# Embedding lookup, three-layer compressed interaction network and a dense head

A Trainium2 kernel in raw Bass, and a series of changes to it. Each change is traced through the code, then its result is given.

The pool engine gathers embeddings for eight blocks of 128 examples, the tensor engine transposes them, and the sync engine stores them as rows in DRAM and reloads them per chunk into `x_self`, `x_shift` and `x_pair`. For each of 32 chunks of 512 columns the vector engine forms pairwise products in jobs of up to four tiles, and the tensor engine contracts them with the weights of three layers into three PSUM banks. A native job passes through the two-slot ring `z_nat`; a split job passes through `z_raw`, `z_hi` and `z_lo`, where the scalar engine copies the high part, the vector engine subtracts it, and three matmuls combine the parts. Counting semaphores with a computed index per job, from `place` and `count`, order the engines, and the last chunk omits the layer 0 jobs that would belong to a following chunk. ReLU results are summed on the pool engine, and a three-layer head on the tensor and scalar engines produces the output.

## The inputs

The reference program's inputs, by name, type and shape:

~~~text
dense_ctx: float32 [1024, 16]
ids: int32 [1024, 39]
tbl_0: float32 [1000, 16]
tbl_1: float32 [12500, 16]
tbl_2: float32 [1250, 16]
tbl_3: float32 [125000, 16]
tbl_4: float32 [12500, 16]
tbl_5: float32 [1250, 16]
tbl_6: float32 [1250, 16]
tbl_7: float32 [125000, 16]
tbl_8: float32 [1000, 16]
tbl_9: float32 [1000, 16]
tbl_10: float32 [12500, 16]
tbl_11: float32 [1000, 16]
tbl_12: float32 [1250, 16]
tbl_13: float32 [1000, 16]
tbl_14: float32 [125000, 16]
tbl_15: float32 [1250, 16]
tbl_16: float32 [125000, 16]
tbl_17: float32 [125000, 16]
tbl_18: float32 [1250, 16]
tbl_19: float32 [125000, 16]
tbl_20: float32 [1250, 16]
tbl_21: float32 [1250, 16]
tbl_22: float32 [1250, 16]
tbl_23: float32 [12500, 16]
tbl_24: float32 [125000, 16]
tbl_25: float32 [125000, 16]
tbl_26: float32 [1250, 16]
tbl_27: float32 [1250, 16]
tbl_28: float32 [12500, 16]
tbl_29: float32 [12500, 16]
tbl_30: float32 [1000, 16]
tbl_31: float32 [125000, 16]
tbl_32: float32 [12500, 16]
tbl_33: float32 [1000, 16]
tbl_34: float32 [1250, 16]
tbl_35: float32 [12500, 16]
tbl_36: float32 [1250, 16]
tbl_37: float32 [1250, 16]
tbl_38: float32 [125000, 16]
W_top1: float32 [272, 512]
b_top1: float32 [512]
W_top2: float32 [512, 256]
b_top2: float32 [256]
W_top3: float32 [256, 1]
L0_rec_W0: float32 [1521, 128]
L0_rec_W1: float32 [2496, 128]
L0_rec_W2: float32 [2496, 128]
L0_rec_b0: float32 [128]
L0_rec_b1: float32 [128]
L0_rec_b2: float32 [128]
~~~

## The kernel

This version passes the check below.

~~~python
from contextlib import ExitStack
import concourse.bass as bass
from concourse import mybir
F32 = mybir.dt.float32
F32R = mybir.dt.float32r
I32 = mybir.dt.int32
U32 = mybir.dt.uint32
ALU = mybir.AluOpType
ACT = mybir.ActivationFunctionType
P = 128
B, F, D = 1024, 39, 16
L, H = 128, 64
DENSE = 16
COLS = B * D
BLOCKS = B // P
CH = 512
DPC = CH // P
QS = D // DPC
CHUNKS = BLOCKS * QS
SHIFTS = (F + 1) // 2
SPT = P // F
P0 = SPT * F
T0 = -(-SHIFTS // SPT)
T1 = -(-F // 2)
XROWS = 2 * T0 * SPT + F
XROWS = F + SPT * T0
GT = 4
M1, M2 = 512, 256
class Job:
    def __init__(self, layer, t0, n, split):
        self.layer, self.t0, self.n, self.split = layer, t0, n, split
        self.parts = P0 if layer == 0 else P
SPLIT = {(0, 0), (1, 1), (1, 3), (2, 1), (2, 3), (2, 2)}
def layer_jobs(layer):
    tiles = T0 if layer == 0 else T1
    return [Job(layer, t, min(GT, tiles - t), (layer, t // GT) in SPLIT) for t in range(0, tiles, GT)]
NATIVE_RING, SPLIT_RING = 2, 2
def plan():
    first, chunk = layer_jobs(0), layer_jobs(1) + layer_jobs(0) + layer_jobs(2)
    start = {}
    for kind in (False, True):
        start[kind] = 0
        for j in first:
            if j.split == kind:
                j.n_before = start[kind]
                start[kind] += 1
    per = {}
    for kind in (False, True):
        per[kind] = 0
        for j in chunk:
            if j.split == kind:
                j.n_before = start[kind] + per[kind]
                per[kind] += 1
    assert per[False] % NATIVE_RING == 0 and per[True] % SPLIT_RING == 0
    return first, chunk, per
def cin_tower(nc, ids, tables, dense_t, w_top1, b_top1, w_top2, b_top2, w_top3,
              w0a, w0b, w1, w2, b0, b1, b2, out):
    first_jobs, chunk_jobs, PER = plan()
    n1, n0 = len(layer_jobs(1)), len(layer_jobs(0))
    jobs1, jobs0, jobs2 = chunk_jobs[:n1], chunk_jobs[n1:n1 + n0], chunk_jobs[n1 + n0:]
    x_dram = nc.dram_tensor("x_rows", (XROWS, COLS), F32, kind="Internal").ap()
    with ExitStack() as ctx:
        def sb(name, shape, dt=F32):
            return ctx.enter_context(nc.sbuf_tensor(name, shape, dt))
        def pb(name):
            return ctx.enter_context(nc.psum_tensor(name, [P, CH], F32))
        def sem(name):
            return ctx.enter_context(nc.semaphore(name))
        ids_all = sb("ids_all", [P, BLOCKS * F], I32)
        ids_now = sb("ids_now", [P, F], I32)
        emb = sb("emb", [P, F * D])
        x_t = sb("x_t", [F, D * P])
        ident = sb("ident", [P, P])
        x_self = sb("x_self", [P0, CH])
        x_shift = sb("x_shift", [P0, T0, CH])
        x_pair = sb("x_pair", [P, T1, CH])
        h1 = sb("h1", [P, CH])
        h2 = sb("h2", [P, CH])
        z_nat = [sb(f"z_nat{i}", [P, GT, CH]) for i in range(NATIVE_RING)]
        z_raw = [sb(f"z_raw{i}", [P, GT, CH]) for i in range(SPLIT_RING)]
        z_hi = [sb(f"z_hi{i}", [P, GT, CH], F32R) for i in range(SPLIT_RING)]
        z_lo = [sb(f"z_lo{i}", [P, GT, CH], F32R) for i in range(SPLIT_RING)]
        r01 = sb("r01", [P, CH])
        r2 = sb("r2", [P, CH])
        acc01 = sb("acc01", [P, CH])
        acc2 = sb("acc2", [P, CH])
        half = sb("half", [P, 2, CH // 2])
        sum01 = sb("sum01", [P, B])
        sum2 = sb("sum2", [P, B])
        dense = sb("dense", [DENSE, B])
        bias = [sb(f"bias{i}", [P, 1]) for i in range(3)]
        w0_sb = sb("w0_sb", [P0, T0, L])
        w_sb = [w0_sb, sb("w1_sb", [P, T1, L]), sb("w2_sb", [P, T1, L])]
        slot = {}
        for j in layer_jobs(0) + layer_jobs(1) + layer_jobs(2):
            if j.split:
                for t in range(j.t0, j.t0 + j.n):
                    slot[j.layer, t] = len(slot)
        w_hi = sb("w_hi", [P, len(slot), L], F32R)
        w_lo = sb("w_lo", [P, len(slot), L], F32R)
        wt1 = x_pair[:, 0:3, :]
        wt2 = x_pair[:, 3:5, :].rearrange("p a (k n) -> p (a k) n", n=M2)
        wt3 = x_pair[:, 5, 0:M2 // P]
        bt1 = x_pair[:, 6, 0:M1 // P]
        bt2 = x_pair[:, 6, 8:8 + M2 // P]
        hid1 = [z_nat[0], z_nat[1]]
        hid2 = [z_raw[0], z_raw[1]]
        y_sb = x_pair[0:1, 7:9, :].rearrange("p a n -> p (a n)")
        ps = [pb("ps_layer0"), pb("ps_layer1"), pb("ps_layer2")]
        ps_t = [pb("ps_t0"), pb("ps_t1")]
        ps_m = [pb("ps_m0"), pb("ps_m1")]
        ids_in = sem("ids_in")
        small_in = sem("small_in")
        w0_in = sem("w0_in")
        w_in = sem("w_in")
        w0_made = sem("w0_made")
        w_hi_made = sem("w_hi_made")
        w_split_made = sem("w_split_made")
        ident_zero = sem("ident_zero")
        ident_made = sem("ident_made")
        ids_copied = sem("ids_copied")
        emb_in = sem("emb_in")
        t_made = sem("t_made")
        t_copied = sem("t_copied")
        x_stored = sem("x_stored")
        x_self_in = sem("x_self_in")
        x_pair_in = [sem(f"x_pair_in{g}") for g in range(n1)]
        nat_made = sem("nat_made")
        nat_used = sem("nat_used")
        raw_made = sem("raw_made")
        hi_made = sem("hi_made")
        lo_made = sem("lo_made")
        pair_used = sem("pair_used")
        h_made = [sem("h1_made"), sem("h2_made")]
        ps0_free = sem("ps0_free")
        r01_made = sem("r01_made")
        r01_used = sem("r01_used")
        r2_made = sem("r2_made")
        r2_used = sem("r2_used")
        folded = sem("folded")
        top_in = sem("top_in")
        ps_m_made = sem("ps_m_made")
        ps_m_read = sem("ps_m_read")
        out_stored = sem("out_stored")
        ps_free = [ps0_free, r01_made, r2_made]
        passed = {nc.sync: sem("sp_passed"), nc.gpsimd: sem("pool_passed"), nc.tensor: sem("pe_passed")}
        def place(job, c):
            absent = job.layer == 2 and type(c) is int and c == CHUNKS - 1
            return job.n_before - absent * sum(j.split == job.split for j in jobs0)
        def count(job, c):
            return place(job, c) + 1 if c is None else c * PER[job.split] + place(job, c) + 1
        def wait_made(eng, job, c):
            wait_apart(eng, raw_made if job.split else nat_made, count(job, c))
        def wait_used(eng, job, c):
            ring = SPLIT_RING if job.split else NATIVE_RING
            eng.wait_ge(pair_used if job.split else nat_used, count(job, c) + ring)
        def wait_apart(eng, s, value):
            eng.wait_ge(s, value)
            eng.sem_inc(passed[eng], 1)
        def blocks(eng, body):
            with eng.Fori(0, BLOCKS - 1) as i:
                body(i, False)
            body(BLOCKS - 1, True)
        def x_cols(row0, dims, c):
            return bass.AP(x_dram.tensor, c * CH + row0 * COLS,
                           [[s * COLS, n] for s, n in dims] + [[1, CH]])
        block = ctx.enter_context(nc.Block())
        @block.sync
        def _(sp):
            sp.dma_start(ids_all[:].rearrange("p (a f) -> p a f", f=F),
                         ids.rearrange("(a p) f -> p a f", p=P)).then_inc(ids_in, 16)
            sp.dma_start(w0_sb[:], w0a).then_inc(w0_in, 16)
            sp.dma_start(z_raw[0][0:P0].rearrange("p a n -> p (a n)")[:, 0:T0 * L],
                         w0b.rearrange("p t l -> p (t l)")).then_inc(w0_in, 16)
            for w, dst in ((w1, w_sb[1]), (w2, w_sb[2])):
                full = F // 2
                sp.dma_start(dst[:, 0:full, :],
                             w[0:full * P, :].rearrange("(t p) l -> p t l", p=P)).then_inc(w_in, 16)
                sp.dma_start(dst[0:H, full, :], w[full * P:F * H, :]).then_inc(w_in, 16)
            for i, b in enumerate((b0, b1, b2)):
                sp.dma_start(bias[i][:], b.rearrange("(p o) -> p o", o=1)).then_inc(small_in, 16)
            sp.dma_start(dense[:], dense_t).then_inc(small_in, 16)
            def store_x(i):
                wait_apart(sp, t_copied, QS * (i + 1))
                cols = bass.AP(x_dram.tensor, i * (D * P), [[COLS, F], [1, D * P]])
                again = bass.AP(x_dram.tensor, i * (D * P) + F * COLS, [[COLS, XROWS - F], [1, D * P]])
                sp.dma_start(cols, x_t[:]).then_inc(x_stored, 16)
                sp.dma_start(again, x_t[0:XROWS - F, :]).then_inc(x_stored, 16)
            def load_shift(c):
                for j in range(SPT):
                    rows = slice(j * F, (j + 1) * F)
                    sp.dma_start(x_self[rows], x_cols(0, [[1, F]], c)).then_inc(x_self_in, 16)
                    sp.dma_start(x_shift[rows], x_cols(j, [[1, F], [SPT, T0]], c)).then_inc(x_self_in, 16)
            def load_pair(g, c):
                t = g * GT
                for odd in range(2):
                    sp.dma_start(x_pair[odd * H:(odd + 1) * H, t:t + GT, :],
                                 x_cols(2 * t + odd, [[0, H], [2, GT]], c)).then_inc(x_pair_in[g], 16)
            store_x(0)
            sp.wait_ge(x_stored, 32)
            load_shift(0)
            for g in range(n1):
                load_pair(g, 0)
            for j in first_jobs:
                wait_made(sp, j, None)
            def body(i, last):
                for q in range(QS):
                    c = i * QS + q
                    end = last and q == QS - 1
                    if q == QS - 1 and not last:
                        wait_apart(sp, x_stored, 32 * (i + 2))
                    if not end:
                        load_shift(c + 1)
                    if q == 2 and not last:
                        store_x(i + 1)
                    if not end:
                        for g, j in enumerate(jobs2):
                            wait_made(sp, j, c)
                            if g == 0:
                                for j0 in jobs0:
                                    wait_made(sp, j0, c)
                            load_pair(g, c + 1)
            blocks(sp, body)
            wait_made(sp, jobs2[-1], CHUNKS - 1)
            wait_made(sp, jobs2[-2], CHUNKS - 1)
            for k in range(2):
                sp.dma_start(wt1[:, k, :], w_top1[k * P:(k + 1) * P, :]).then_inc(top_in, 16)
            sp.dma_start(wt1[0:DENSE, 2, :], w_top1[2 * P:, :]).then_inc(top_in, 16)
            sp.dma_start(wt2, w_top2.rearrange("(k p) n -> p k n", p=P)).then_inc(top_in, 16)
            sp.dma_start(wt3, w_top3).then_inc(top_in, 16)
            sp.dma_start(bt1, b_top1).then_inc(top_in, 16)
            sp.dma_start(bt2, b_top2).then_inc(top_in, 16)
            sp.wait_ge(ps_m_read, 2 * (M1 + M2) // P + 2)
            sp.dma_start(out.rearrange("b o -> o b"), y_sb).then_inc(out_stored, 16)
            sp.wait_ge(out_stored, 16)
        @block.gpsimd
        def _(pool):
            nc.gpsimd.memset(ident[:], 0.0).then_inc(ident_zero, 1)
            pool.wait_ge(ident_zero, 1)
            nc.gpsimd.affine_select(out=ident[:], in_=ident[:], compare_op=ALU.not_equal, fill=1.0, base=0,
                                    pattern=[[-1, P]], channel_multiplier=1).then_inc(ident_made, 1)
            pool.sem_inc(r01_used, 1)
            pool.sem_inc(r2_used, 1)
            pool.wait_ge(ids_in, 16)
            def next_ids(i):
                if not (type(i) is int and i == 0):
                    wait_apart(pool, emb_in, 16 * F * i)
                nc.gpsimd.tensor_copy(ids_now[:], ids_all[:, bass.ds(i * F, F)]).then_inc(ids_copied, 1)
                wait_apart(pool, ids_copied, i + 1)
            def gather(f0, f1):
                for f in range(f0, f1):
                    nc.gpsimd.indirect_dma_start(
                        out=emb[:, f * D:(f + 1) * D], out_offset=None, in_=tables[f],
                        in_offset=bass.IndirectOffsetOnAxis(ap=ids_now[:, f:f + 1].bitcast(U32), axis=0),
                    ).then_inc(emb_in, 16)
            next_ids(0)
            gather(0, F)
            pool.wait_ge(t_made, QS)
            next_ids(1)
            gather(0, F // 2)
            def add(acc, r, q, made, used, c):
                wait_apart(pool, made, c + 2)
                if q == 0:
                    nc.gpsimd.tensor_copy(acc[:], r[:]).then_inc(used, 1)
                else:
                    nc.gpsimd.tensor_tensor(acc[:], acc[:], r[:], ALU.add).then_inc(used, 1)
                wait_apart(pool, used, c + 2)
            def body(i, last):
                for q in range(QS):
                    c = i * QS + q
                    add(acc01, r01, q, r01_made, r01_used, c)
                    if not last:
                        if q == 0:
                            gather(F // 2, F)
                        if q == 2:
                            wait_apart(pool, t_made, QS * (i + 2))
                    add(acc2, r2, q, r2_made, r2_used, c)
                for n, (acc, total) in enumerate(((acc01, sum01), (acc2, sum2))):
                    nc.gpsimd.tensor_tensor(half[:, n, :], acc[:, 0:CH // 2], acc[:, CH // 2:CH],
                                            ALU.add).then_inc(folded, 1)
                pool.wait_ge(folded, 4 * i + 2)
                for n, (acc, total) in enumerate(((acc01, sum01), (acc2, sum2))):
                    nc.gpsimd.tensor_tensor(total[:, bass.ds(i * P, P)], half[:, n, 0:P], half[:, n, P:2 * P],
                                            ALU.add).then_inc(folded, 1)
            with pool.Fori(0, BLOCKS - 2) as i:
                body(i, False)
                next_ids(i + 2)
                gather(0, F // 2)
            body(BLOCKS - 2, False)
            body(BLOCKS - 1, True)
        @block.scalar
        def _(act):
            for free in ps_free:
                act.sem_inc(free, 1)
            act.wait_ge(w0_made, 2)
            act.wait_ge(w_in, 64)
            for (layer, t), s in slot.items():
                rows = P0 if layer == 0 else P
                last_w = nc.scalar.activation(w_hi[0:rows, s, :], w_sb[layer][0:rows, t, :], ACT.Copy)
            last_w.then_inc(w_hi_made, 1)
            act.wait_ge(small_in, 64)
            def copy_x(i):
                if type(i) is not int:
                    act.wait_ge(x_stored, 32 * i)
                for k in range(QS):
                    act.wait_ge(t_made, QS * i + k + 1)
                    nc.scalar.activation(x_t[:, k * CH:(k + 1) * CH], ps_t[k % 2][0:F, :],
                                         ACT.Copy).then_inc(t_copied, 1)
            def split_hi(job, c):
                if job.split:
                    n = count(job, c)
                    act.wait_ge(raw_made, n)
                    act.wait_ge(pair_used, n)
                    k = place(job, c) % SPLIT_RING
                    nc.scalar.activation(z_hi[k][0:job.parts, 0:job.n, :], z_raw[k][0:job.parts, 0:job.n, :],
                                         ACT.Copy).then_inc(hi_made, 1)
            def relu_h(layer, h, last_job, c):
                wait_used(act, last_job, c)
                nc.scalar.activation(h[0:H, :], ps[layer][0:H, :], ACT.Relu, bias=bias[layer][0:H, :])
                nc.scalar.activation(h[H:P, :], ps[layer][0:H, :], ACT.Relu,
                                     bias=bias[layer][0:H, :]).then_inc(h_made[layer], 1)
            def relu_direct0(c):
                act.wait_ge(r01_used, c + 1)
                nc.scalar.activation(r01[0:H, :], ps[0][H:P, :], ACT.Relu,
                                     bias=bias[0][H:P, :]).then_inc(ps_free[0], 1)
            def relu2(c):
                wait_used(act, jobs2[-1], c)
                act.wait_ge(r2_used, c + 1)
                nc.scalar.activation(r2[:], ps[2][:], ACT.Relu, bias=bias[2][:]).then_inc(r2_made, 1)
            copy_x(0)
            for j in first_jobs:
                split_hi(j, None)
            relu_h(0, h1, first_jobs[-1], None)
            def body(i, last):
                for q in range(QS):
                    c = i * QS + q
                    end = last and q == QS - 1
                    relu_direct0(c)
                    for j in jobs1:
                        split_hi(j, c)
                    if not end:
                        for j in jobs0:
                            split_hi(j, c)
                    relu_h(1, h2, jobs1[-1], c)
                    nc.scalar.activation(r01[H:P, :], ps[1][H:P, :], ACT.Relu,
                                         bias=bias[1][H:P, :]).then_inc(r01_made, 1)
                    for g, j in enumerate(jobs2):
                        split_hi(j, c)
                        if g == 2 and not end:
                            relu_h(0, h1, jobs0[-1], c)
                    relu2(c)
                    if q == 1 and not last:
                        copy_x(i + 1)
            blocks(act, body)
            act.wait_ge(top_in, 7 * 16)
            n = 0
            for hid, b, ms in ((hid1, bt1, M1 // P), (hid2, bt2, M2 // P)):
                for half_b in range(2):
                    for m in range(ms):
                        act.wait_ge(ps_m_made, n + 1)
                        nc.scalar.activation(hid[half_b][:, m, :], ps_m[n % 2][:], ACT.Relu,
                                             bias=b[:, m:m + 1]).then_inc(ps_m_read, 1)
                        n += 1
            for half_b in range(2):
                act.wait_ge(ps_m_made, n + 1)
                nc.scalar.activation(y_sb[:, half_b * CH:(half_b + 1) * CH], ps_m[n % 2][0:1, :],
                                     ACT.Copy).then_inc(ps_m_read, 1)
                n += 1
        @block.vector
        def _(dve):
            dve.sem_inc(lo_made, SPLIT_RING)
            nc.vector.memset(w_sb[1][H:P, T1 - 1, :], 0.0)
            nc.vector.memset(w_sb[2][H:P, T1 - 1, :], 0.0).then_inc(w0_made, 1)
            dve.wait_ge(w0_in, 32)
            nc.vector.tensor_tensor(w0_sb[:].rearrange("p t l -> p (t l)"), w0_sb[:].rearrange("p t l -> p (t l)"),
                                    z_raw[0][0:P0].rearrange("p a n -> p (a n)")[:, 0:T0 * L],
                                    ALU.add).then_inc(w0_made, 1)
            dve.wait_ge(w_hi_made, 1)
            for (layer, t), s in slot.items():
                rows = P0 if layer == 0 else P
                last_w = nc.vector.tensor_tensor(w_lo[0:rows, s, :], w_sb[layer][0:rows, t, :],
                                                 w_hi[0:rows, s, :].bitcast(F32), ALU.subtract)
            last_w.then_inc(w_split_made, 1)
            def product(job, c, x, h):
                n = count(job, c)
                k = place(job, c)
                if job.split:
                    dst, made = z_raw[k % SPLIT_RING], raw_made
                    dve.wait_ge(lo_made, n)
                else:
                    dst, made = z_nat[k % NATIVE_RING], nat_made
                    dve.wait_ge(nat_used, n)
                rows = job.parts
                nc.vector.tensor_tensor(dst[0:rows, 0:job.n, :], x,
                                        h.rearrange("p (o n) -> p o n", o=1).broadcast_to([rows, job.n, CH]),
                                        ALU.mult).then_inc(made, 1)
            def split_lo(job, c):
                dve.wait_ge(hi_made, count(job, c))
                k = place(job, c) % SPLIT_RING
                rows = job.parts
                nc.vector.tensor_tensor(z_lo[k][0:rows, 0:job.n, :], z_raw[k][0:rows, 0:job.n, :],
                                        z_hi[k][0:rows, 0:job.n, :].bitcast(F32),
                                        ALU.subtract).then_inc(lo_made, 1)
            def layer(jobs, c, chunk_of_x, h, wait_x):
                pending = None
                for g, j in enumerate(jobs):
                    wait_x(g)
                    x = x_shift[:, j.t0:j.t0 + j.n, :] if j.layer == 0 else x_pair[:, j.t0:j.t0 + j.n, :]
                    product(j, c, x, h)
                    if pending is not None:
                        split_lo(pending, c)
                    pending = j if j.split else None
                if pending is not None:
                    split_lo(pending, c)
            def layer0(jobs, c, chunk):
                def wait_x(g):
                    if g == 0:
                        dve.wait_ge(x_self_in, 2 * SPT * 16 * (chunk + 1))
                layer(jobs, c, chunk, x_self[:], wait_x)
            layer0(first_jobs, None, 0)
            def body(i, last):
                for q in range(QS):
                    c = i * QS + q
                    dve.wait_ge(h_made[0], c + 1)
                    layer(jobs1, c, c, h1[:], lambda g: dve.wait_ge(x_pair_in[g], 32 * (c + 1)))
                    if not (last and q == QS - 1):
                        layer0(jobs0, c, c + 1)
                    dve.wait_ge(h_made[1], c + 1)
                    layer(jobs2, c, c, h2[:], lambda g: None)
            blocks(dve, body)
        @block.tensor
        def _(pe):
            pe.sem_inc(nat_used, NATIVE_RING)
            pe.sem_inc(pair_used, SPLIT_RING)
            pe.wait_ge(ident_made, 1)
            def transposes(i):
                wait_apart(pe, emb_in, 16 * F * (i + 1))
                rows = emb[:].rearrange("p (f d) -> p d f", d=D)
                for k in range(QS):
                    n = QS * i + k
                    if not (type(n) is int and n < 2):
                        wait_apart(pe, t_copied, n - 1)
                    for d in range(DPC):
                        last_t = nc.tensor.transpose(ps_t[k % 2][0:F, d * P:(d + 1) * P],
                                                     rows[:, k * DPC + d, :], ident[:])
                    last_t.then_inc(t_made, 1)
            def contract(jobs, c, bank, free):
                pe.wait_ge(ps_free[bank], free)
                for j in jobs:
                    rows = j.parts
                    n = count(j, c)
                    first, last = j is jobs[0], j is jobs[-1]
                    if j.split:
                        pe.wait_ge(lo_made, n + SPLIT_RING)
                        k = place(j, c) % SPLIT_RING
                        for t in range(j.n):
                            s = slot[j.layer, j.t0 + t]
                            for p, (w, z) in enumerate(((w_hi, z_hi), (w_lo, z_hi), (w_hi, z_lo))):
                                mm = nc.tensor.matmul(ps[bank][:], w[0:rows, s, :], z[k][0:rows, t, :],
                                                      start=first and t == 0 and p == 0,
                                                      stop=last and t == j.n - 1 and p == 2)
                        mm.then_inc(pair_used, 1)
                    else:
                        pe.wait_ge(nat_made, n)
                        k = place(j, c) % NATIVE_RING
                        for t in range(j.n):
                            mm = nc.tensor.matmul(ps[bank][:], w_sb[j.layer][0:rows, j.t0 + t, :],
                                                  z_nat[k][0:rows, t, :],
                                                  start=first and t == 0, stop=last and t == j.n - 1)
                        mm.then_inc(nat_used, 1)
            transposes(0)
            pe.wait_ge(w0_made, 2)
            pe.wait_ge(w_split_made, 1)
            contract(first_jobs, None, 0, 1)
            pe.wait_ge(w_in, 64)
            def body(i, last):
                for q in range(QS):
                    c = i * QS + q
                    contract(jobs1, c, 1, c + 1)
                    if not (last and q == QS - 1):
                        contract(jobs0, c, 0, c + 2)
                    contract(jobs2, c, 2, c + 1)
                    if q == 1 and not last:
                        transposes(i + 1)
            blocks(pe, body)
            pe.wait_ge(top_in, 7 * 16)
            pe.wait_ge(folded, 4 * BLOCKS)
            n = 0
            for half_b in range(2):
                cols = slice(half_b * CH, (half_b + 1) * CH)
                for m in range(M1 // P):
                    if n >= 2:
                        pe.wait_ge(ps_m_read, n - 1)
                    for k, (w, z) in enumerate(((wt1[:, 0], sum01), (wt1[:, 1], sum2), (wt1[0:DENSE, 2], dense))):
                        mm = nc.tensor.matmul(ps_m[n % 2][:], w[:, m * P:(m + 1) * P], z[:, cols],
                                              start=k == 0, stop=k == 2)
                    mm.then_inc(ps_m_made, 1)
                    n += 1
            for half_b in range(2):
                for m in range(M2 // P):
                    pe.wait_ge(ps_m_read, max(n - 1, (half_b + 1) * (M1 // P)))
                    for k in range(M1 // P):
                        mm = nc.tensor.matmul(ps_m[n % 2][:], wt2[:, k, m * P:(m + 1) * P], hid1[half_b][:, k, :],
                                              start=k == 0, stop=k == M1 // P - 1)
                    mm.then_inc(ps_m_made, 1)
                    n += 1
            for half_b in range(2):
                pe.wait_ge(ps_m_read, max(n - 1, 2 * M1 // P + (half_b + 1) * (M2 // P)))
                for k in range(M2 // P):
                    mm = nc.tensor.matmul(ps_m[n % 2][0:1, :], wt3[:, k:k + 1], hid2[half_b][:, k, :],
                                          start=k == 0, stop=k == M2 // P - 1)
                mm.then_inc(ps_m_made, 1)
                n += 1
def pair_rows():
    import numpy as np
    a = np.full((T0, SPT, F), -1)
    b = np.full((T0, SPT, F), -1)
    for t in range(T0):
        for j in range(SPT):
            s = t * SPT + j
            if s < SHIFTS:
                for f in range(F):
                    g = (f + s) % F
                    a[t, j, f] = f * F + g
                    if s:
                        b[t, j, f] = g * F + f
    return a, b
def kernel(**inputs):
    import numpy as np
    import concourse.bacc as bacc
    from concourse.bass_utils import run_bass_kernel_spmd
    nc = bacc.Bacc("TRN2", target_bir_lowering=False, num_devices=1)
    arrays = {}
    def give(name, a):
        a = np.ascontiguousarray(a)
        arrays[name] = a
        return nc.dram_tensor(name, a.shape, mybir.dt.from_np(a.dtype), kind="ExternalInput").ap()
    w0 = np.asarray(inputs["L0_rec_W0"])
    w0 = np.concatenate([w0, np.zeros((1, L), w0.dtype)])
    pairs = [w0[rows].transpose(1, 2, 0, 3).reshape(P0, T0, L) for rows in pair_rows()]
    args = [
        give("ids", np.asarray(inputs["ids"])),
        [give(f"tbl_{f}", np.asarray(inputs[f"tbl_{f}"])) for f in range(F)],
        give("dense_t", np.asarray(inputs["dense_ctx"]).T),
        give("w_top1", np.asarray(inputs["W_top1"])),
        give("b_top1", np.asarray(inputs["b_top1"]).reshape(M1 // P, P).T),
        give("w_top2", np.asarray(inputs["W_top2"])),
        give("b_top2", np.asarray(inputs["b_top2"]).reshape(M2 // P, P).T),
        give("w_top3", np.asarray(inputs["W_top3"]).reshape(M2 // P, P).T),
        give("w0a", pairs[0]),
        give("w0b", pairs[1]),
        give("w1", np.asarray(inputs["L0_rec_W1"])),
        give("w2", np.asarray(inputs["L0_rec_W2"])),
        give("b0", np.asarray(inputs["L0_rec_b0"])),
        give("b1", np.asarray(inputs["L0_rec_b1"])),
        give("b2", np.asarray(inputs["L0_rec_b2"])),
    ]
    out = nc.dram_tensor("y", (B, 1), F32, kind="ExternalOutput").ap()
    cin_tower(nc, *args, out)
    r = run_bass_kernel_spmd(nc, [arrays], core_ids=[0])
    return r.results[0]["y"]
~~~

## The check

Each version is built for the chip and then run in the instruction-level simulator with its race detector on. The run must end, and the outputs must be finite and agree with the reference within bounds. A version can fail by a data race (a PSUM bank conflict among them), a semaphore race, a deadlock, NaN or inf, wrong values, a read of memory that it has not written, or a refusal by the build. The simulator fills memory that was never written with NaN and refuses most reads of bytes that still belong to an earlier tile.

## Change 1, to the kernel above

~~~diff
--- before.py
+++ after.py
@@ -30,7 +30,7 @@
     def __init__(self, layer, t0, n, split):
         self.layer, self.t0, self.n, self.split = layer, t0, n, split
         self.parts = P0 if layer == 0 else P
-SPLIT = {(0, 0), (1, 1), (1, 3), (2, 1), (2, 3), (2, 2)}
+SPLIT = {(1, 1), (1, 3), (2, 1), (2, 3)}
 def layer_jobs(layer):
     tiles = T0 if layer == 0 else T1
     return [Job(layer, t, min(GT, tiles - t), (layer, t // GT) in SPLIT) for t in range(0, tiles, GT)]
~~~

The change takes `(0, 0)` and `(2, 2)` out of `SPLIT`, so those two jobs use the native fp32 path instead of the split one. Two things are to be checked: whether the `z_nat` and `z_raw` ring positions from `place` agree with `count` in every chunk, the last included, and whether `relu_h(0, ...)` at `g == 2` overwrites `h1` only after its last reader.

`first_jobs` is now two native jobs, so `start` is 2 native and 0 split, and `PER` is 8 and 4, both even. `place` modulo 2 therefore equals `count` minus one modulo 2, and successive jobs of a kind alternate slots. In chunk 31 `place` subtracts 2 from native `jobs2` and 0 from split ones. `(2, 0)`, `(2, 2)`, `(2, 4)` get 254, 255, 256, behind `(1, 4)` at 253; `(2, 1)` and `(2, 3)` get 127 and 128. The increments total 2 + 248 + 6 = 256 and 128. Product n waits for `nat_used` or `lo_made` of n, each starting at 2, so job n − 2 has been read from its slot.

`h1` is read by the `jobs1` products of chunk c, the last being `(1, 4)`, native number 8c + 5. `relu_h(0, ...)` waits for `nat_used` 8c + 9, that is 8c + 7 contractions, the last that of `(0, 1)`. That contraction waited for `nat_made` 8c + 7, raised after `(1, 4)` on the vector engine. Its bank wait needs `relu_direct0(c)`, and the contractions before it need the `split_hi` calls of `jobs1`; both stand earlier on the scalar engine, so the wait is met and `h1` is free.

Verdict: it passes the check.

Result: the version passed the check.

## Change 2, on top of change 1

~~~diff
--- before.py
+++ after.py
@@ -35,6 +35,7 @@
     tiles = T0 if layer == 0 else T1
     return [Job(layer, t, min(GT, tiles - t), (layer, t // GT) in SPLIT) for t in range(0, tiles, GT)]
 NATIVE_RING, SPLIT_RING = 2, 2
+EARLY = 1
 def plan():
     first, chunk = layer_jobs(0), layer_jobs(1) + layer_jobs(0) + layer_jobs(2)
     start = {}
@@ -327,10 +328,13 @@
                 wait_used(act, jobs2[-1], c)
                 act.wait_ge(r2_used, c + 1)
                 nc.scalar.activation(r2[:], ps[2][:], ACT.Relu, bias=bias[2][:]).then_inc(r2_made, 1)
+            early = [j for j in jobs1 if j.split][:EARLY]
             copy_x(0)
             for j in first_jobs:
                 split_hi(j, None)
             relu_h(0, h1, first_jobs[-1], None)
+            for j in early:
+                split_hi(j, 0)
             def body(i, last):
                 for q in range(QS):
                     c = i * QS + q
@@ -348,6 +352,9 @@
                         split_hi(j, c)
                         if g == 2 and not end:
                             relu_h(0, h1, jobs0[-1], c)
+                    if not end:
+                        for j in early:
+                            split_hi(j, c + 1)
                     relu2(c)
                     if q == 1 and not last:
                         copy_x(i + 1)
~~~

The change adds `EARLY` and calls `split_hi` for the first split job of `jobs1` ahead of its chunk, leaving the loop over `jobs1` as it was. Two things are to be checked: whether `hi_made` rises exactly once per split job, so that `split_lo` waits for the right `z_hi`, and whether no `z_hi` slot is written while `split_lo` or a matmul may read it.

`early` holds job `(1, 1)`, which in chunk 0 has count 1 and slot `z_hi[0]`. `split_hi(j, 0)` copies it ahead of `body`, and the unchanged loop `for j in jobs1:` copies it again in chunk 0. Both copies carry `.then_inc(hi_made, 1)`, so `hi_made` reaches 2 with one job split. `split_lo` of `(1, 3)` waits for exactly 2, so it can read `z_hi[1]` before any copy has filled it. That fault would harm a chip too.

The second copy waits for `raw_made` 1 and `pair_used` 1. The first copy already waited for the same `raw_made`, and `pair_used` starts at `SPLIT_RING`, which is 2. Between the copies stands only `relu_direct0(0)`, whose `r01_used` wait is met by the pool engine's initial increment. No wait thus follows the completion of the first copy, nor the `split_lo` read that its increment releases.

The second write of `z_hi[0]` is unordered against the first write: a data race. It is met before the over-count, because `hi_made` can reach 2 only when this second copy completes.

Verdict: it fails with a data race.

Result: the version failed with a data race.

~~~text
RaceCondition: Single-core race (core 0)
WRITE(z_hi0) without proper synchronization with prior op WRITE(z_hi0) which is Activation instruction #23, but this WRITE is only synchronized with Activation instructions through #22.
Prior Instruction I-1189 : ACT Activation wait:S[pair_used]>=1 out=[dt.float32r@z_hi0_set:[[2048, 128], [1, 2048]]] in=[dt.float32@z_raw0_set:[[2048, 128], [1, 2048]], 0, 1, 0] func=ActivationFunctionType.Copy  update:S[hi_made]++1
Current Instruction I-1207 : ACT Activation wait:S[pair_used]>=R[Activation_tmp_1203] out=[dt.float32r@z_hi0_set:[[2048, 128], [1, 2048]]] in=[dt.float32@z_raw0_set:[[2048, 128], [1, 2048]], 0, 1, 0] func=ActivationFunctionType.Copy  update:S[hi_made]++1
~~~

## Change 3, to the kernel above

~~~diff
--- before.py
+++ after.py
@@ -35,6 +35,7 @@
     tiles = T0 if layer == 0 else T1
     return [Job(layer, t, min(GT, tiles - t), (layer, t // GT) in SPLIT) for t in range(0, tiles, GT)]
 NATIVE_RING, SPLIT_RING = 2, 2
+EARLY = 1
 def plan():
     first, chunk = layer_jobs(0), layer_jobs(1) + layer_jobs(0) + layer_jobs(2)
     start = {}
@@ -327,17 +328,21 @@
                 wait_used(act, jobs2[-1], c)
                 act.wait_ge(r2_used, c + 1)
                 nc.scalar.activation(r2[:], ps[2][:], ACT.Relu, bias=bias[2][:]).then_inc(r2_made, 1)
+            early = [j for j in jobs1 if j.split][:EARLY]
             copy_x(0)
             for j in first_jobs:
                 split_hi(j, None)
             relu_h(0, h1, first_jobs[-1], None)
+            for j in early:
+                split_hi(j, 0)
             def body(i, last):
                 for q in range(QS):
                     c = i * QS + q
                     end = last and q == QS - 1
                     relu_direct0(c)
                     for j in jobs1:
-                        split_hi(j, c)
+                        if j not in early:
+                            split_hi(j, c)
                     if not end:
                         for j in jobs0:
                             split_hi(j, c)
@@ -348,6 +353,9 @@
                         split_hi(j, c)
                         if g == 2 and not end:
                             relu_h(0, h1, jobs0[-1], c)
+                    if not end:
+                        for j in early:
+                            split_hi(j, c + 1)
                     relu2(c)
                     if q == 1 and not last:
                         copy_x(i + 1)
~~~

The change moves `split_hi` for the first split job of `jobs1` to the end of the preceding chunk, before `relu2`, and skips it in its old place. Two things are to be checked: whether the early wait on `raw_made` can be met before `relu2(c)` and `copy_x(i + 1)` run, and whether `hi_made` still rises once per split job in `count` order.

In chunk c + 1 job `(1, 1)` has count 6c + 8. Its product follows, on the vector engine, `split_lo` of `(2, 3)` and the wait for `h_made[0]` of c + 2; `split_hi` of `(2, 3)` and `relu_h(0, ...)` both precede the early call. The product of `(1, 0)` needs `nat_used` 6c + 8, met by the contraction of `(2, 0)`. The early `pair_used` of 6c + 8 is met by that of `(2, 2)`. Both contractions belong to chunk c and need `r2_made` c + 1: the initial increment and c calls ending at `relu2(c - 1)`. For q == 1, `load_pair(g, c + 1)` precedes `store_x(i + 1)`, which stands in q == 2, so `copy_x(i + 1)` is not needed either.

Before `body` the scalar engine splits `(0, 0)` with count 1 and `(1, 1)` with count 2. The latter's `raw_made` 2 needs nothing later from the scalar engine than `h_made[0]` 1, raised just before, and its `pair_used` 2 is the initial value. Each chunk then splits `(1, 3)`, `(0, 0)`, `(2, 1)`, `(2, 2)`, `(2, 3)`, counts 6c + 3 to 6c + 7, and then 6c + 8. Chunk 31 splits 189 to 192. `if j not in early` keeps this to one increment per job, in `count` order.

Verdict: it passes the check.

Result: the version passed the check.
